# A change to a kernel

A Trainium2 kernel in Tile for eight cores. Each change is traced through the code before it is run; then its result is given, and at the end why.

## The inputs

From the reference program:

~~~python
kernel_name = 'mk_flamingo_gated_d1_seqx_r4_825e32'
~~~

The reference program's inputs, by name, type and shape, before any split over the cores:

~~~text
x: bfloat16 [4, 512, 512]
ctx_1024: bfloat16 [4, 512, 256]
g_xattn: bfloat16 [1]
g_ffn: bfloat16 [1]
L0_xattn_Wq: bfloat16 [128, 256]
L0_xattn_bq: bfloat16 [128]
L0_xattn_Wk: bfloat16 [128, 256]
L0_xattn_bk: bfloat16 [128]
L0_ffn_W_up: bfloat16 [2048, 512]
L0_ffn_W_gate: bfloat16 [2048, 512]
L0_ffn_W_down: bfloat16 [512, 2048]
~~~

## The kernel

This version passes the check below.

~~~python
import concourse.bass as bass
import concourse.tile as tile
from concourse import mybir
from concourse.libnrt import PhysicalAddress, get_dma_mask_from_physical, logical_to_physical_core_id
F32 = mybir.dt.float32
BF16 = mybir.dt.bfloat16
U16 = mybir.dt.uint16
ALU = mybir.AluOpType
ACT = mybir.ActivationFunctionType
AX = mybir.AxisListType
ET = mybir.EngineType
G8 = [list(range(8))]
NW = 2048 * 512
def input_shard_spec():
    b = ("core_a", "core_b")
    e = ("core_a", "core_b", "hbm")
    return {
        "x": (b, "hbm", None),
        "ctx_1024": (b, None, None),
        "L0_ffn_W_up": (e, None),
        "L0_ffn_W_gate": (e, None),
        "L0_ffn_W_down": (None, e),
    }
def kernel(tc, ins, outs):
    with (
        tc.sbuf_pool(name="sb", bufs=1) as sb,
        tc.psum_pool(name="ps", bufs=1) as pp,
        tc.manual_schedule(engines={ET.PE, ET.Activation, ET.DVE, ET.Pool, ET.SP}),
    ):
        _body(tc, ins, outs, sb, pp)
def _body(tc, ins, outs, sb, pp):
    nc = tc.nc
    V, S, PE = nc.vector, nc.scalar, nc.tensor
    out = outs[0][:, :, :].flatten_outer_dims()
    x_in = ins["x"][:, :, :].flatten_outer_dims()
    ctx_in = ins["ctx_1024"][:, :, :].flatten_outer_dims()
    def T(shape, dt, name):
        return sb.tile(shape, dt, name=name)
    def PB(k, shape, dt=F32):
        return pp.tile(shape, dt, name=f"bank{k}", tag=f"bank{k}")
    wraw = T([128, 3, 1024], BF16, "wraw")
    xs = T([128, 2, 512], BF16, "xs")
    cs = T([128, 4, 256], BF16, "cs")
    wqk = T([128, 2, 256], BF16, "wqk")
    bqk = T([128, 2], BF16, "bqk")
    gg = T([128, 2], BF16, "gg")
    nc.sync.dma_start(out=cs[:], in_=ctx_in.rearrange("(t p) c -> p t c", p=128))
    nc.sync.dma_start(out=wqk[:, 0], in_=ins["L0_xattn_Wq"][:, :])
    nc.sync.dma_start(out=wqk[:, 1], in_=ins["L0_xattn_Wk"][:, :])
    nc.sync.dma_start(out=wraw[:, 0].rearrange("p (j d) -> p j d", j=2), in_=ins["L0_ffn_W_up"][:, :].rearrange("(j p) d -> p j d", p=128))
    nc.sync.dma_start(out=wraw[:, 1].rearrange("p (j d) -> p j d", j=2), in_=ins["L0_ffn_W_gate"][:, :].rearrange("(j p) d -> p j d", p=128))
    nc.sync.dma_start(out=xs[:], in_=x_in.rearrange("(t p) d -> p t d", p=128))
    nc.sync.dma_start(out=wraw[:, 2].rearrange("p (t e) -> p t e", t=4), in_=ins["L0_ffn_W_down"][:, :].rearrange("(t p) e -> p t e", p=128))
    S.preload_act_table_set("natural_log_exp_and_others")
    S.dma_start(out=bqk[:, 0:1], in_=ins["L0_xattn_bq"][:].unsqueeze(1))
    S.dma_start(out=bqk[:, 1:2], in_=ins["L0_xattn_bk"][:].unsqueeze(1))
    S.dma_start(out=gg[:, 0:1], in_=ins["g_xattn"][:].unsqueeze(0).to_broadcast([128, 1]))
    S.dma_start(out=gg[:, 1:2], in_=ins["g_ffn"][:].unsqueeze(0).to_broadcast([128, 1]))
    stat_all = T([128, 8, 2], F32, "stat_all")
    stat_d = T([128, 8, 2], F32, "stat_d")
    w_all = [[T([128, 8, 4, 128], BF16, f"w_all{m}{j}") for j in range(2)] for m in range(2)]
    wd_all = [T([128, 8, 512], BF16, f"wd_all{j}") for j in range(2)]
    o_all = [T([128, 8, 256], BF16, f"o_all{k}") for k in range(4)]
    zw = T([128, 128], BF16, "zw")
    nc.vector.memset(zw[:], 0.0)
    with tc.collective(
        replica_groups=G8,
        shared_outs=[stat_all[:], stat_d[:]] + [w_all[m][j][:] for m in range(2) for j in range(2)] + [t[:] for t in wd_all] + [t[:] for t in o_all],
        sems=12,
    ) as cc:
        def bcast(k, dst, src, pat="R p f -> S p R f"):
            n = cc.remote_dma_broadcast_einops(dst, src, remote_sem=cc.sems[k], repeat=pat)
            cc.wait_inc(cc.sems[k], n, acquire=[dst])
        ident = T([128, 128], BF16, "ident")
        V.memset(ident[:], 1.0)
        nc.gpsimd.affine_select(out=ident[:], in_=ident[:], compare_op=ALU.is_equal, fill=0.0, base=0, pattern=[[-1, 128]], channel_multiplier=1)
        onesb = T([128, 128], BF16, "onesb")
        V.memset(onesb[:], 1.0)
        invd = T([128, 128], BF16, "invd")
        V.memset(invd[:], 1.0 / 512)
        ones = T([128, 128], F32, "ones")
        V.memset(ones[:], 1.0)
        pst = T([128, 4], F32, "pst")
        V.memset(pst[:], 0.0)
        c192 = T([128, 1], F32, "c192")
        V.memset(c192[:], 192.0)
        eps = T([128, 1], F32, "eps")
        V.memset(eps[:], 1e-5)
        misc = PB(7, [128, 512])
        wmp = PB(1, [128, 128])
        def warm(n):
            for _ in range(n):
                PE.matmul(wmp[:], zw[:], zw[:], start=True, stop=True)
        warm(23)
        cT = T([128, 2, 512], BF16, "cT")
        pc = [PB(3, [128, 512], BF16), PB(4, [128, 512], BF16)]
        for c in range(2):
            for t in range(4):
                PE.transpose(pc[c][:, t * 128:(t + 1) * 128], cs[:, t, c * 128:(c + 1) * 128], ident[:])
        wqkT = T([128, 2, 2, 128], BF16, "wqkT")
        pw = PB(2, [128, 2, 2, 128], BF16)
        for m in range(2):
            for c in range(2):
                PE.transpose(pw[:, m, c], wqk[:, m, c * 128:(c + 1) * 128], ident[:])
        S.copy(cT[:, 0], pc[0][:])
        bqf = T([128, 2], F32, "bqf")
        V.tensor_copy(bqf[:], bqk[:])
        V.tensor_copy(cT[:, 1], pc[1][:])
        V.tensor_copy(wqkT[:], pw[:])
        tg = T([128, 2], F32, "tg")
        warm(7)
        qkT = T([128, 2, 512], BF16, "qkT")
        pq = [PB(5 + m, [128, 512]) for m in range(2)]
        for m in range(2):
            for c in range(2):
                PE.matmul(pq[m][:], wqkT[:, m, c], cT[:, c], start=(c == 0), stop=(c == 1))
        wabs = T([128, 3, 1024], U16, "wabs")
        wTp = [None] * 3
        def w_abs(m):
            V.tensor_scalar(out=wabs[:, m], in0=wraw[:, m].bitcast(U16), scalar1=0x7FFF, scalar2=None, op0=ALU.bitwise_and)
        def w_transpose(m, bank):
            wTp[m] = PB(bank, [128, 1024], BF16)
            for j in range(2):
                for t in range(4):
                    if m < 2:
                        src = wraw[:, m].rearrange("p (j d) -> p j d", j=2)[:, j, t * 128:(t + 1) * 128]
                    else:
                        src = wraw[:, 2].rearrange("p (t e) -> p t e", t=4)[:, t, j * 128:(j + 1) * 128]
                    PE.transpose(wTp[m][:, (j * 4 + t) * 128:(j * 4 + t + 1) * 128], src, ident[:])
        def w_sum(m):
            for k in range(8):
                PE.matmul(misc[:, m:m + 1], wabs[:, m, k * 128:(k + 1) * 128].bitcast(BF16), onesb[:, 0:1], start=(k == 0), stop=(k == 7))
        w_abs(0)
        w_abs(1)
        w_transpose(0, 0)
        w_sum(0)
        w_sum(1)
        S.activation(out=qkT[:, 0], in_=pq[0][:], func=ACT.Identity, bias=bqf[:, 0:1])
        S.activation(out=tg[:], in_=gg[:], func=ACT.Exp, scale=2.0)
        V.tensor_scalar(out=qkT[:, 1], in0=pq[1][:], scalar1=bqf[:, 1:2], scalar2=None, op0=ALU.add)
        V.tensor_copy(pst[:, 0:2], misc[:, 0:2])
        bcast(0, stat_all[:], pst[:, 0:2])
        V.tensor_scalar(out=tg[:], in0=tg[:], scalar1=1.0, scalar2=None, op0=ALU.add)
        V.reciprocal(tg[:], tg[:])
        V.tensor_scalar(out=tg[:], in0=tg[:], scalar1=-2.0, scalar2=1.0, op0=ALU.mult, op1=ALU.add)
        xsq = T([128, 512], BF16, "xsq")
        ssq = T([128, 2], F32, "ssq")
        for t in range(2):
            S.activation(out=xsq[:], in_=xs[:, t], func=ACT.Square, accum_out=ssq[:, t:t + 1])
        warm(6)
        P = T([128, 4, 512], BF16, "P")
        PT = T([128, 4, 512], BF16, "PT")
        nmx = T([128, 4], F32, "nmx")
        Z = T([128, 4], F32, "Z")
        dc = T([128, 4], F32, "dc")
        dcb = T([128, 4], BF16, "dcb")
        D = T([128, 4, 128], BF16, "D")
        pe = [None] * 4
        def energy(i):
            pe[i] = PB(3 + i, [128, 512])
            PE.matmul(pe[i][:], qkT[:, 0, i * 128:(i + 1) * 128], qkT[:, 1], start=True, stop=True)
        def rowmax(i):
            V.tensor_reduce(out=nmx[:, i:i + 1], in_=pe[i][:], axis=AX.X, op=ALU.max, negate=True)
        def expo(i):
            S.activation(out=P[:, i], in_=pe[i][:], func=ACT.Exp, bias=nmx[:, i:i + 1], accum_out=Z[:, i:i + 1])
        def recip(i):
            V.reciprocal(dc[:, i:i + 1], Z[:, i:i + 1])
        def diag(i):
            V.tensor_scalar(out=D[:, i], in0=ident[:], scalar1=dc[:, i:i + 1], scalar2=tg[:, 0:1], op0=ALU.mult, op1=ALU.mult)
            nc.gpsimd.tensor_scalar(out=dcb[:, i:i + 1], in0=dc[:, i:i + 1], scalar1=tg[:, 0:1], scalar2=1.0 / 512, op0=ALU.mult, op1=ALU.mult)
        def ptrans(i):
            pt = PB(3 + i, [128, 4, 128])
            for j in range(4):
                PE.matmul(pt[:, j], P[:, i, j * 128:(j + 1) * 128], D[:, i], start=True, stop=True)
            return pt
        def pcol(i):
            for j in range(4):
                PE.matmul(misc[:, 64 + j * 4 + i:65 + j * 4 + i], P[:, i, j * 128:(j + 1) * 128], dcb[:, i:i + 1], start=True, stop=True)
        def pevac(i, pt, eng):
            if eng is V:
                V.tensor_copy(PT[:, :, i * 128:(i + 1) * 128], pt[:])
            else:
                S.copy(PT[:, :, i * 128:(i + 1) * 128], pt[:])
        scl = T([128, 4], F32, "scl")
        inv = T([128, 4], F32, "inv")
        qa = [T([128, 512], BF16, f"qa{k}") for k in range(6)]
        qw = [T([128, 512], BF16, f"qw{k}") for k in range(6)]
        def q_round(m, j, eng):
            k = m * 2 + j
            src = wTp[m][:, j * 512:(j + 1) * 512]
            if eng is V:
                V.tensor_scalar(out=qa[k][:], in0=src, scalar1=inv[:, m:m + 1], scalar2=192.0, op0=ALU.mult, op1=ALU.add)
            else:
                S.activation(out=qa[k][:], in_=src, func=ACT.Identity, scale=inv[:, m:m + 1], bias=c192[:])
        def q_clip(m, j):
            k = m * 2 + j
            V.tensor_scalar(out=qa[k][:], in0=qa[k][:], scalar1=193.0, scalar2=191.0, op0=ALU.min, op1=ALU.max)
        def q_send(m, j):
            k = m * 2 + j
            V.tensor_scalar(out=qw[k][:], in0=qa[k][:], scalar1=192.0, scalar2=None, op0=ALU.subtract)
            dst = wd_all[j][:] if m == 2 else w_all[m][j][:].rearrange("p r t e -> p r (t e)")
            bcast(2 + k, dst, qw[k][:])
        for i in range(4):
            energy(i)
        rowmax(0)
        rowmax(1)
        expo(0)
        expo(1)
        PE.matmul(misc[:, 8:24], ones[:], stat_all[:].rearrange("p r f -> p (r f)"), start=True, stop=True)
        pxt = PB(2, [128, 4, 256], BF16)
        for t in range(2):
            for j in range(4):
                PE.transpose(pxt[:, j, t * 128:(t + 1) * 128], xs[:, t, j * 128:(j + 1) * 128], ident[:])
        rowmax(2)
        V.tensor_reduce(out=scl[:, 0:2], in_=misc[:, 8:24].rearrange("p (r f) -> p f r", r=8), axis=AX.X, op=ALU.add)
        expo(2)
        rowmax(3)
        V.tensor_scalar(out=scl[:, 0:2], in0=scl[:, 0:2], scalar1=1.0 / NW, scalar2=1e-8, op0=ALU.mult, op1=ALU.add)
        recip(0)
        V.reciprocal(inv[:, 0:2], scl[:, 0:2])
        expo(3)
        recip(1)
        q_round(0, 0, V)
        diag(0)
        q_clip(0, 0)
        diag(1)
        q_send(0, 0)
        recip(2)
        warm(16)
        pt0 = ptrans(0)
        pcol(0)
        pt1 = ptrans(1)
        pcol(1)
        xT = T([128, 4, 256], BF16, "xT")
        S.copy(xT[:], pxt[:])
        pevac(0, pt0, S)
        diag(2)
        recip(3)
        pt2 = ptrans(2)
        pcol(2)
        pevac(2, pt2, S)
        pevac(1, pt1, V)
        diag(3)
        pt3 = ptrans(3)
        pcol(3)
        mx = T([128, 2], F32, "mx")
        mxb = T([128, 2], BF16, "mxb")
        var = T([128, 2], F32, "var")
        lv = T([128, 2], F32, "lv")
        sd = T([128, 2], F32, "sd")
        R1 = T([128, 2], F32, "R1")
        e2 = T([128, 2], F32, "e2")
        ml = T([128, 2], F32, "ml")
        Ds = T([128, 2, 128], BF16, "Ds")
        De = T([128, 2, 128], BF16, "De")
        for t in range(2):
            for j in range(4):
                PE.matmul(misc[:, 128 + t:129 + t], xT[:, j, t * 128:(t + 1) * 128], invd[:, 0:1], start=(j == 0), stop=(j == 3))
        V.tensor_copy(mx[:], misc[:, 128:130])
        abb = T([128, 4], BF16, "abb")
        with nc.allow_low_precision("bf16 like the probabilities themselves"):
            V.tensor_reduce(out=abb[:], in_=misc[:, 64:80].rearrange("p (j i) -> p j i", i=4), axis=AX.X, op=ALU.add)
        V.tensor_tensor(out=var[:], in0=mx[:], in1=mx[:], op=ALU.mult)
        V.tensor_copy(mxb[:], mx[:])
        V.scalar_tensor_tensor(out=var[:], in0=ssq[:], scalar=1.0 / 512, in1=var[:], op0=ALU.mult, op1=ALU.subtract)
        pevac(3, pt3, V)
        S.activation(out=lv[:], in_=var[:], func=ACT.Ln, bias=eps[:])
        S.activation(out=sd[:], in_=lv[:], func=ACT.Exp, scale=0.5)
        for t in range(2):
            S.activation(out=Ds[:, t], in_=ident[:], func=ACT.Copy, scale=sd[:, t:t + 1])
        S.activation(out=R1[:], in_=lv[:], func=ACT.Exp, scale=-0.5)
        x2T = [None] * 4
        def xmix(i):
            x2T[i] = PB(3 + i, [128, 256])
            for j in range(4):
                PE.matmul(x2T[i][:], PT[:, j, i * 128:(i + 1) * 128], xT[:, j], start=(j == 0), stop=False)
        def xadd(i):
            for t in range(2):
                PE.matmul(x2T[i][:, t * 128:(t + 1) * 128], xs[:, t, i * 128:(i + 1) * 128], Ds[:, t], start=False, stop=(t == 1))
        xmix(0)
        pM = PB(2, [128, 256])
        for j in range(4):
            PE.matmul(pM[:], abb[:, j:j + 1].to_broadcast([128, 128]), xT[:, j], start=(j == 0), stop=False)
        xmix(1)
        xmix(2)
        for t in range(2):
            PE.matmul(pM[:, t * 128:(t + 1) * 128], mxb[:, t:t + 1].to_broadcast([128, 128]), Ds[:, t], start=False, stop=(t == 1))
        for i in range(3):
            xadd(i)
        w_transpose(1, 1)
        xmix(3)
        xadd(3)
        mean = T([128, 256], F32, "mean")
        S.copy(mean[:], pM[:])
        hT = T([128, 4, 256], BF16, "hT")
        sq = T([128, 4, 256], BF16, "sq")
        q_round(1, 0, V)
        V.tensor_scalar(out=e2[:], in0=var[:], scalar1=1e-5, scalar2=1e-5, op0=ALU.add, op1=ALU.mult)
        q_clip(1, 0)
        w_abs(2)
        q_send(1, 0)
        q_round(0, 1, V)
        w_transpose(2, 0)
        w_sum(2)
        for i in range(4):
            V.tensor_tensor(out=hT[:, i], in0=x2T[i][:], in1=mean[:], op=ALU.subtract)
            S.activation(out=sq[:, i], in_=hT[:, i], func=ACT.Square)
        for t in range(2):
            V.tensor_scalar(out=De[:, t], in0=ident[:], scalar1=e2[:, t:t + 1], scalar2=None, op0=ALU.mult)
        V.tensor_copy(pst[:, 2:3], misc[:, 2:3])
        bcast(1, stat_d[:], pst[:, 2:4])
        q_clip(0, 1)
        q_round(1, 1, V)
        q_send(0, 1)
        q_clip(1, 1)
        V.tensor_scalar(out=ml[:], in0=mx[:], scalar1=tg[:, 0:1], scalar2=None, op0=ALU.mult)
        q_send(1, 1)
        def proj(m, j, r2, bank):
            b = PB(bank, [128, 2, 256])
            for u in range(2):
                for t in range(4):
                    PE.matmul(b[:, u], w_all[m][j][:, r2 * 2 + u, t], hT[:, t], start=(t == 0), stop=(t == 3))
            return b
        ups = [proj(0, 0, 0, 3)]
        pv = PB(7, [128, 512])
        for j in range(4):
            PE.matmul(pv[:, 0:256], invd[:], sq[:, j], start=(j == 0), stop=False)
        for t in range(2):
            PE.matmul(pv[:, t * 128:(t + 1) * 128], onesb[:], De[:, t], start=False, stop=(t == 1))
        for t in range(2):
            for j in range(4):
                PE.matmul(pv[:, 256 + t:257 + t], sq[:, j, t * 128:(t + 1) * 128], invd[:, 0:1], start=(j == 0), stop=False)
            PE.matmul(pv[:, 256 + t:257 + t], De[:, t], onesb[:, 0:1], start=False, stop=True)
            for j in range(4):
                PE.matmul(pv[:, 258 + t:259 + t], xT[:, j, t * 128:(t + 1) * 128], abb[:, j:j + 1], start=(j == 0), stop=(j == 3))
        Rx = T([128, 258], F32, "Rx")
        R = Rx[:, 0:256]
        Rl = Rx[:, 256:258]
        S.activation(out=Rx[:], in_=pv[:, 0:258], func=ACT.Ln)
        S.activation(out=Rx[:], in_=Rx[:], func=ACT.Exp, scale=-0.5)
        S.preload_act_table_set("silu_and_others")
        V.tensor_tensor(out=ml[:], in0=pv[:, 258:260], in1=ml[:], op=ALU.subtract)
        V.tensor_tensor(out=ml[:], in0=ml[:], in1=R1[:], op=ALU.mult)
        V.tensor_tensor(out=ml[:], in0=ml[:], in1=mx[:], op=ALU.add)
        hid = T([128, 2, 8, 256], BF16, "hid")
        def flat(a):
            return a.rearrange("p a b -> p (a b)")
        def upscale(pu):
            su = sb.tile([128, 2, 256], F32, name="su", tag="su", bufs=3)
            V.tensor_tensor(out=su[:], in0=pu[:], in1=R.unsqueeze(1).to_broadcast([128, 2, 256]), op=ALU.mult)
            sl = sb.tile([128, 512], F32, name="sl", tag="sl", bufs=4)
            S.activation(out=sl[:], in_=flat(su[:]), func=ACT.Silu, scale=scl[:, 0:1])
            return sl
        def gated(j, r2, sl, pg):
            V.tensor_tensor(out=flat(hid[:, j, r2 * 2:r2 * 2 + 2]), in0=sl[:], in1=flat(pg[:]), op=ALU.mult)
        ups.append(proj(0, 0, 1, 4))
        ups.append(proj(0, 0, 2, 5))
        ups.append(proj(0, 0, 3, 6))
        sls = [upscale(u) for u in ups[:3]]
        gs = [proj(1, 0, 0, 1)]
        gated(0, 0, sls[0], gs[0])
        sls.append(upscale(ups[3]))
        gs.append(proj(1, 0, 1, 2))
        gated(0, 1, sls[1], gs[1])
        gs.append(proj(1, 0, 2, 3))
        gated(0, 2, sls[2], gs[2])
        PE.matmul(pv[:, 272:288], ones[:], stat_d[:].rearrange("p r f -> p (r f)"), start=True, stop=True)
        V.tensor_reduce(out=scl[:, 2:3], in_=pv[:, 272:288].rearrange("p (r f) -> p f r", r=8)[:, 0:1], axis=AX.X, op=ALU.add)
        V.tensor_scalar(out=scl[:, 2:3], in0=scl[:, 2:3], scalar1=1.0 / NW, scalar2=1e-8, op0=ALU.mult, op1=ALU.add)
        V.reciprocal(inv[:, 2:3], scl[:, 2:3])
        for j in range(2):
            q_round(2, j, V)
            q_clip(2, j)
            q_send(2, j)
        gs.append(proj(1, 0, 3, 4))
        gated(0, 3, sls[3], gs[3])
        cf = T([128, 2], F32, "cf")
        V.tensor_scalar(out=cf[:], in0=Rl, scalar1=scl[:, 1:2], scalar2=scl[:, 2:3], op0=ALU.mult, op1=ALU.mult)
        V.tensor_scalar(out=cf[:], in0=cf[:], scalar1=tg[:, 1:2], scalar2=None, op0=ALU.mult)
        pu = proj(0, 1, 0, 5)
        sl = upscale(pu)
        pg = proj(1, 1, 0, 6)
        gated(1, 0, sl, pg)
        x2 = T([128, 2, 512], F32, "x2")
        ph = PB(1, [128, 2, 512], BF16)
        for t in range(2):
            for i in range(4):
                PE.transpose(ph[:, t, i * 128:(i + 1) * 128], hT[:, i, t * 128:(t + 1) * 128], ident[:])
        for t in range(2):
            S.activation(out=x2[:, t], in_=ph[:, t], func=ACT.Identity, scale=R1[:, t:t + 1], bias=ml[:, t:t + 1])
        order = [2, 3, 4, 5, 6, 0]
        for r2 in range(1, 4):
            pu = proj(0, 1, r2, order[2 * r2 - 2])
            sl = upscale(pu)
            pg = proj(1, 1, r2, order[2 * r2 - 1])
            gated(1, r2, sl, pg)
        om = T([128, 2, 512], BF16, "om")
        for t in range(2):
            for c in range(2):
                po = PB([1, 2, 3, 4][t * 2 + c], [128, 256])
                cc_ = slice(c * 256, (c + 1) * 256)
                for j in range(2):
                    for r in range(8):
                        PE.matmul(po[:], hid[:, j, r, t * 128:(t + 1) * 128], wd_all[j][:, r, cc_], start=(j == 0 and r == 0), stop=(j == 1 and r == 7))
                V.scalar_tensor_tensor(out=om[:, t, cc_], in0=po[:], scalar=cf[:, t:t + 1], in1=x2[:, t, cc_], op0=ALU.mult, op1=ALU.add)
        outv = out.rearrange("(r t p) d -> t p r d", r=8, t=2)
        for arm in tc.SwitchCoreId([ET.Pool, ET.SP], n=256):
            rank = arm.logical % 8
            phys = [logical_to_physical_core_id(arm.logical - rank + r, arm.node_id_4, trn_type="TRN2") for r in range(8)]
            dst = PhysicalAddress.from_phys(phys[0])
            mask = [get_dma_mask_from_physical(p, phys[0]) for p in phys]
            total = sum(bin(m).count("1") for m in mask[1:])
            for t in range(2):
                for c in range(2):
                    cc_ = slice(c * 256, (c + 1) * 256)
                    k = t * 2 + c
                    if rank:
                        cc.remote_dma(
                            o_all[k][:, rank],
                            om[:, t, cc_],
                            remote_sem=cc.sems[8 + k],
                            pid=dst.pnc,
                            routing_id=dst.rid,
                            dma_engine_mask=mask[rank],
                        )
                    else:
                        nc.sync.dma_start(out=outv[t][:, 0, cc_], in_=om[:, t, cc_])
                        cc.wait_inc(cc.sems[8 + k], total, acquire=[o_all[k][:]])
                        nc.sync.dma_start(out=outv[t][:, 1:8, cc_], in_=o_all[k][:, 1:8])
~~~

## The check

Each version is built for the chip and then run in the instruction-level simulator with its race detector on. The run must end, and the outputs must be finite and agree with the reference within bounds. A version can fail by a data race, a semaphore race, a deadlock, NaN or inf, wrong values, a read of memory that it has not written, or a refusal by the build. The simulator fills memory that was never written with NaN and refuses most reads of bytes that still belong to an earlier tile. Tile gives a tile its slot at its first write; tiles of one tag take their slots in the order in which the code first writes them, while other ready work may be reordered; a deadlock over slots is found when the kernel is built.

## Change 1, to the kernel above

~~~diff
--- before.py
+++ after.py
@@ -45,17 +45,17 @@
     bqk = T([128, 2], BF16, "bqk")
     gg = T([128, 2], BF16, "gg")
     nc.sync.dma_start(out=cs[:], in_=ctx_in.rearrange("(t p) c -> p t c", p=128))
+    nc.sync.dma_start(out=wqk[:, 1], in_=ins["L0_xattn_Wk"][:, :])
     nc.sync.dma_start(out=wqk[:, 0], in_=ins["L0_xattn_Wq"][:, :])
-    nc.sync.dma_start(out=wqk[:, 1], in_=ins["L0_xattn_Wk"][:, :])
     nc.sync.dma_start(out=wraw[:, 0].rearrange("p (j d) -> p j d", j=2), in_=ins["L0_ffn_W_up"][:, :].rearrange("(j p) d -> p j d", p=128))
+    nc.sync.dma_start(out=bqk[:, 0:1], in_=ins["L0_xattn_bq"][:].unsqueeze(1))
+    nc.sync.dma_start(out=bqk[:, 1:2], in_=ins["L0_xattn_bk"][:].unsqueeze(1))
+    nc.sync.dma_start(out=xs[:], in_=x_in.rearrange("(t p) d -> p t d", p=128))
     nc.sync.dma_start(out=wraw[:, 1].rearrange("p (j d) -> p j d", j=2), in_=ins["L0_ffn_W_gate"][:, :].rearrange("(j p) d -> p j d", p=128))
-    nc.sync.dma_start(out=xs[:], in_=x_in.rearrange("(t p) d -> p t d", p=128))
+    nc.sync.dma_start(out=gg[:, 0:1], in_=ins["g_xattn"][:].unsqueeze(0).to_broadcast([128, 1]))
+    nc.sync.dma_start(out=gg[:, 1:2], in_=ins["g_ffn"][:].unsqueeze(0).to_broadcast([128, 1]))
     nc.sync.dma_start(out=wraw[:, 2].rearrange("p (t e) -> p t e", t=4), in_=ins["L0_ffn_W_down"][:, :].rearrange("(t p) e -> p t e", p=128))
     S.preload_act_table_set("natural_log_exp_and_others")
-    S.dma_start(out=bqk[:, 0:1], in_=ins["L0_xattn_bq"][:].unsqueeze(1))
-    S.dma_start(out=bqk[:, 1:2], in_=ins["L0_xattn_bk"][:].unsqueeze(1))
-    S.dma_start(out=gg[:, 0:1], in_=ins["g_xattn"][:].unsqueeze(0).to_broadcast([128, 1]))
-    S.dma_start(out=gg[:, 1:2], in_=ins["g_ffn"][:].unsqueeze(0).to_broadcast([128, 1]))
     stat_all = T([128, 8, 2], F32, "stat_all")
     stat_d = T([128, 8, 2], F32, "stat_d")
     w_all = [[T([128, 8, 4, 128], BF16, f"w_all{m}{j}") for j in range(2)] for m in range(2)]
@@ -86,7 +86,6 @@
         V.memset(c192[:], 192.0)
         eps = T([128, 1], F32, "eps")
         V.memset(eps[:], 1e-5)
-        misc = PB(7, [128, 512])
         wmp = PB(1, [128, 128])
         def warm(n):
             for _ in range(n):
@@ -98,22 +97,25 @@
             for t in range(4):
                 PE.transpose(pc[c][:, t * 128:(t + 1) * 128], cs[:, t, c * 128:(c + 1) * 128], ident[:])
         wqkT = T([128, 2, 2, 128], BF16, "wqkT")
-        pw = PB(2, [128, 2, 2, 128], BF16)
-        for m in range(2):
+        pw = [PB(2, [128, 2, 128], BF16), PB(7, [128, 2, 128], BF16)]
+        for m in (1, 0):
             for c in range(2):
-                PE.transpose(pw[:, m, c], wqk[:, m, c * 128:(c + 1) * 128], ident[:])
+                PE.transpose(pw[m][:, c], wqk[:, m, c * 128:(c + 1) * 128], ident[:])
         S.copy(cT[:, 0], pc[0][:])
+        V.tensor_copy(cT[:, 1], pc[1][:])
+        S.copy(wqkT[:, 1], pw[1][:])
+        V.tensor_copy(wqkT[:, 0], pw[0][:])
         bqf = T([128, 2], F32, "bqf")
         V.tensor_copy(bqf[:], bqk[:])
-        V.tensor_copy(cT[:, 1], pc[1][:])
-        V.tensor_copy(wqkT[:], pw[:])
         tg = T([128, 2], F32, "tg")
-        warm(7)
+        warm(6)
+        B = [5, 6, 3, 4]
         qkT = T([128, 2, 512], BF16, "qkT")
-        pq = [PB(5 + m, [128, 512]) for m in range(2)]
-        for m in range(2):
-            for c in range(2):
-                PE.matmul(pq[m][:], wqkT[:, m, c], cT[:, c], start=(c == 0), stop=(c == 1))
+        pq = [[PB(B[2 - 2 * m + n], [128, 256]) for n in range(2)] for m in range(2)]
+        for m in (1, 0):
+            for n in range(2):
+                for c in range(2):
+                    PE.matmul(pq[m][n][:], wqkT[:, m, c], cT[:, c, n * 256:(n + 1) * 256], start=(c == 0), stop=(c == 1))
         wabs = T([128, 3, 1024], U16, "wabs")
         wTp = [None] * 3
         def w_abs(m):
@@ -131,23 +133,17 @@
             for k in range(8):
                 PE.matmul(misc[:, m:m + 1], wabs[:, m, k * 128:(k + 1) * 128].bitcast(BF16), onesb[:, 0:1], start=(k == 0), stop=(k == 7))
         w_abs(0)
-        w_abs(1)
         w_transpose(0, 0)
+        for m in (1, 0):
+            S.activation(out=qkT[:, m, 0:256], in_=pq[m][0][:], func=ACT.Identity, bias=bqf[:, m:m + 1])
+            V.tensor_scalar(out=qkT[:, m, 256:512], in0=pq[m][1][:], scalar1=bqf[:, m:m + 1], scalar2=None, op0=ALU.add)
+        misc = PB(7, [128, 512])
         w_sum(0)
-        w_sum(1)
-        S.activation(out=qkT[:, 0], in_=pq[0][:], func=ACT.Identity, bias=bqf[:, 0:1])
-        S.activation(out=tg[:], in_=gg[:], func=ACT.Exp, scale=2.0)
-        V.tensor_scalar(out=qkT[:, 1], in0=pq[1][:], scalar1=bqf[:, 1:2], scalar2=None, op0=ALU.add)
-        V.tensor_copy(pst[:, 0:2], misc[:, 0:2])
-        bcast(0, stat_all[:], pst[:, 0:2])
-        V.tensor_scalar(out=tg[:], in0=tg[:], scalar1=1.0, scalar2=None, op0=ALU.add)
-        V.reciprocal(tg[:], tg[:])
-        V.tensor_scalar(out=tg[:], in0=tg[:], scalar1=-2.0, scalar2=1.0, op0=ALU.mult, op1=ALU.add)
         xsq = T([128, 512], BF16, "xsq")
         ssq = T([128, 2], F32, "ssq")
-        for t in range(2):
-            S.activation(out=xsq[:], in_=xs[:, t], func=ACT.Square, accum_out=ssq[:, t:t + 1])
-        warm(6)
+        S.activation(out=xsq[:], in_=xs[:, 0], func=ACT.Square, accum_out=ssq[:, 0:1])
+        w_abs(1)
+        warm(4)
         P = T([128, 4, 512], BF16, "P")
         PT = T([128, 4, 512], BF16, "PT")
         nmx = T([128, 4], F32, "nmx")
@@ -157,7 +153,7 @@
         D = T([128, 4, 128], BF16, "D")
         pe = [None] * 4
         def energy(i):
-            pe[i] = PB(3 + i, [128, 512])
+            pe[i] = PB(B[i], [128, 512])
             PE.matmul(pe[i][:], qkT[:, 0, i * 128:(i + 1) * 128], qkT[:, 1], start=True, stop=True)
         def rowmax(i):
             V.tensor_reduce(out=nmx[:, i:i + 1], in_=pe[i][:], axis=AX.X, op=ALU.max, negate=True)
@@ -169,7 +165,7 @@
             V.tensor_scalar(out=D[:, i], in0=ident[:], scalar1=dc[:, i:i + 1], scalar2=tg[:, 0:1], op0=ALU.mult, op1=ALU.mult)
             nc.gpsimd.tensor_scalar(out=dcb[:, i:i + 1], in0=dc[:, i:i + 1], scalar1=tg[:, 0:1], scalar2=1.0 / 512, op0=ALU.mult, op1=ALU.mult)
         def ptrans(i):
-            pt = PB(3 + i, [128, 4, 128])
+            pt = PB(B[i], [128, 4, 128])
             for j in range(4):
                 PE.matmul(pt[:, j], P[:, i, j * 128:(j + 1) * 128], D[:, i], start=True, stop=True)
             return pt
@@ -202,47 +198,44 @@
             bcast(2 + k, dst, qw[k][:])
         for i in range(4):
             energy(i)
+        w_sum(1)
+        S.activation(out=tg[:], in_=gg[:], func=ACT.Exp, scale=2.0)
+        S.activation(out=xsq[:], in_=xs[:, 1], func=ACT.Square, accum_out=ssq[:, 1:2])
         rowmax(0)
+        V.tensor_copy(pst[:, 0:2], misc[:, 0:2])
+        bcast(0, stat_all[:], pst[:, 0:2])
+        expo(0)
+        pxt = PB(2, [128, 4, 256], BF16)
+        for t in range(2):
+            for j in range(4):
+                PE.transpose(pxt[:, j, t * 128:(t + 1) * 128], xs[:, t, j * 128:(j + 1) * 128], ident[:])
+        w_transpose(1, 1)
+        PE.matmul(misc[:, 8:24], ones[:], stat_all[:].rearrange("p r f -> p (r f)"), start=True, stop=True)
         rowmax(1)
-        expo(0)
+        V.tensor_scalar(out=tg[:], in0=tg[:], scalar1=1.0, scalar2=None, op0=ALU.add)
         expo(1)
-        PE.matmul(misc[:, 8:24], ones[:], stat_all[:].rearrange("p r f -> p (r f)"), start=True, stop=True)
-        pxt = PB(2, [128, 4, 256], BF16)
-        for t in range(2):
-            for j in range(4):
-                PE.transpose(pxt[:, j, t * 128:(t + 1) * 128], xs[:, t, j * 128:(j + 1) * 128], ident[:])
         rowmax(2)
+        V.reciprocal(tg[:], tg[:])
+        recip(0)
+        expo(2)
+        V.tensor_scalar(out=tg[:], in0=tg[:], scalar1=-2.0, scalar2=1.0, op0=ALU.mult, op1=ALU.add)
+        rowmax(3)
         V.tensor_reduce(out=scl[:, 0:2], in_=misc[:, 8:24].rearrange("p (r f) -> p f r", r=8), axis=AX.X, op=ALU.add)
-        expo(2)
-        rowmax(3)
+        diag(0)
+        pt0 = ptrans(0)
         V.tensor_scalar(out=scl[:, 0:2], in0=scl[:, 0:2], scalar1=1.0 / NW, scalar2=1e-8, op0=ALU.mult, op1=ALU.add)
-        recip(0)
+        recip(1)
         V.reciprocal(inv[:, 0:2], scl[:, 0:2])
         expo(3)
-        recip(1)
+        xT = T([128, 4, 256], BF16, "xT")
+        diag(1)
+        V.tensor_copy(xT[:], pxt[:])
+        pt1 = ptrans(1)
         q_round(0, 0, V)
-        diag(0)
-        q_clip(0, 0)
-        diag(1)
-        q_send(0, 0)
         recip(2)
-        warm(16)
-        pt0 = ptrans(0)
-        pcol(0)
-        pt1 = ptrans(1)
-        pcol(1)
-        xT = T([128, 4, 256], BF16, "xT")
-        S.copy(xT[:], pxt[:])
-        pevac(0, pt0, S)
-        diag(2)
-        recip(3)
-        pt2 = ptrans(2)
-        pcol(2)
-        pevac(2, pt2, S)
-        pevac(1, pt1, V)
-        diag(3)
-        pt3 = ptrans(3)
-        pcol(3)
+        for t in range(2):
+            for j in range(4):
+                PE.matmul(misc[:, 128 + t:129 + t], xT[:, j, t * 128:(t + 1) * 128], invd[:, 0:1], start=(j == 0), stop=(j == 3))
         mx = T([128, 2], F32, "mx")
         mxb = T([128, 2], BF16, "mxb")
         var = T([128, 2], F32, "var")
@@ -253,67 +246,72 @@
         ml = T([128, 2], F32, "ml")
         Ds = T([128, 2, 128], BF16, "Ds")
         De = T([128, 2, 128], BF16, "De")
-        for t in range(2):
-            for j in range(4):
-                PE.matmul(misc[:, 128 + t:129 + t], xT[:, j, t * 128:(t + 1) * 128], invd[:, 0:1], start=(j == 0), stop=(j == 3))
+        q_clip(0, 0)
+        diag(2)
+        q_send(0, 0)
+        pt2 = ptrans(2)
         V.tensor_copy(mx[:], misc[:, 128:130])
+        recip(3)
+        V.tensor_tensor(out=var[:], in0=mx[:], in1=mx[:], op=ALU.mult)
+        diag(3)
+        V.scalar_tensor_tensor(out=var[:], in0=ssq[:], scalar=1.0 / 512, in1=var[:], op0=ALU.mult, op1=ALU.subtract)
+        V.tensor_copy(mxb[:], mx[:])
+        pevac(0, pt0, S)
+        S.activation(out=lv[:], in_=var[:], func=ACT.Ln, bias=eps[:])
+        S.activation(out=sd[:], in_=lv[:], func=ACT.Exp, scale=0.5)
+        pevac(1, pt1, S)
+        pevac(2, pt2, S)
+        x2T = [None] * 2
+        def xmix(i):
+            if i % 2 == 0:
+                x2T[i // 2] = PB(B[i // 2], [128, 2, 256])
+            o = x2T[i // 2][:, i % 2]
+            for j in range(4):
+                PE.matmul(o, PT[:, j, i * 128:(i + 1) * 128], xT[:, j], start=(j == 0), stop=False)
+            for t in range(2):
+                PE.matmul(o[:, t * 128:(t + 1) * 128], xs[:, t, i * 128:(i + 1) * 128], Ds[:, t], start=False, stop=(t == 1))
+        pt3 = ptrans(3)
+        pevac(3, pt3, S)
+        for t in range(2):
+            V.tensor_scalar(out=Ds[:, t], in0=ident[:], scalar1=sd[:, t:t + 1], scalar2=None, op0=ALU.mult)
+        q_round(1, 0, V)
+        xmix(0)
+        for i in range(4):
+            pcol(i)
         abb = T([128, 4], BF16, "abb")
         with nc.allow_low_precision("bf16 like the probabilities themselves"):
             V.tensor_reduce(out=abb[:], in_=misc[:, 64:80].rearrange("p (j i) -> p j i", i=4), axis=AX.X, op=ALU.add)
-        V.tensor_tensor(out=var[:], in0=mx[:], in1=mx[:], op=ALU.mult)
-        V.tensor_copy(mxb[:], mx[:])
-        V.scalar_tensor_tensor(out=var[:], in0=ssq[:], scalar=1.0 / 512, in1=var[:], op0=ALU.mult, op1=ALU.subtract)
-        pevac(3, pt3, V)
-        S.activation(out=lv[:], in_=var[:], func=ACT.Ln, bias=eps[:])
-        S.activation(out=sd[:], in_=lv[:], func=ACT.Exp, scale=0.5)
-        for t in range(2):
-            S.activation(out=Ds[:, t], in_=ident[:], func=ACT.Copy, scale=sd[:, t:t + 1])
-        S.activation(out=R1[:], in_=lv[:], func=ACT.Exp, scale=-0.5)
-        x2T = [None] * 4
-        def xmix(i):
-            x2T[i] = PB(3 + i, [128, 256])
-            for j in range(4):
-                PE.matmul(x2T[i][:], PT[:, j, i * 128:(i + 1) * 128], xT[:, j], start=(j == 0), stop=False)
-        def xadd(i):
-            for t in range(2):
-                PE.matmul(x2T[i][:, t * 128:(t + 1) * 128], xs[:, t, i * 128:(i + 1) * 128], Ds[:, t], start=False, stop=(t == 1))
-        xmix(0)
+        q_clip(1, 0)
+        V.tensor_scalar(out=e2[:], in0=var[:], scalar1=1e-5, scalar2=1e-5, op0=ALU.add, op1=ALU.mult)
+        q_send(1, 0)
+        w_abs(2)
+        xmix(1)
         pM = PB(2, [128, 256])
         for j in range(4):
             PE.matmul(pM[:], abb[:, j:j + 1].to_broadcast([128, 128]), xT[:, j], start=(j == 0), stop=False)
-        xmix(1)
-        xmix(2)
         for t in range(2):
             PE.matmul(pM[:, t * 128:(t + 1) * 128], mxb[:, t:t + 1].to_broadcast([128, 128]), Ds[:, t], start=False, stop=(t == 1))
-        for i in range(3):
-            xadd(i)
-        w_transpose(1, 1)
-        xmix(3)
-        xadd(3)
         mean = T([128, 256], F32, "mean")
         S.copy(mean[:], pM[:])
+        xmix(2)
+        xmix(3)
+        w_sum(2)
         hT = T([128, 4, 256], BF16, "hT")
         sq = T([128, 4, 256], BF16, "sq")
-        q_round(1, 0, V)
-        V.tensor_scalar(out=e2[:], in0=var[:], scalar1=1e-5, scalar2=1e-5, op0=ALU.add, op1=ALU.mult)
-        q_clip(1, 0)
-        w_abs(2)
-        q_send(1, 0)
-        q_round(0, 1, V)
-        w_transpose(2, 0)
-        w_sum(2)
+        for t in range(2):
+            V.tensor_scalar(out=De[:, t], in0=ident[:], scalar1=e2[:, t:t + 1], scalar2=None, op0=ALU.mult)
         for i in range(4):
-            V.tensor_tensor(out=hT[:, i], in0=x2T[i][:], in1=mean[:], op=ALU.subtract)
+            V.tensor_tensor(out=hT[:, i], in0=x2T[i // 2][:, i % 2], in1=mean[:], op=ALU.subtract)
             S.activation(out=sq[:, i], in_=hT[:, i], func=ACT.Square)
-        for t in range(2):
-            V.tensor_scalar(out=De[:, t], in0=ident[:], scalar1=e2[:, t:t + 1], scalar2=None, op0=ALU.mult)
+        S.activation(out=R1[:], in_=lv[:], func=ACT.Exp, scale=-0.5)
         V.tensor_copy(pst[:, 2:3], misc[:, 2:3])
         bcast(1, stat_d[:], pst[:, 2:4])
+        q_round(0, 1, V)
+        V.tensor_scalar(out=ml[:], in0=mx[:], scalar1=tg[:, 0:1], scalar2=None, op0=ALU.mult)
         q_clip(0, 1)
         q_round(1, 1, V)
         q_send(0, 1)
         q_clip(1, 1)
-        V.tensor_scalar(out=ml[:], in0=mx[:], scalar1=tg[:, 0:1], scalar2=None, op0=ALU.mult)
         q_send(1, 1)
         def proj(m, j, r2, bank):
             b = PB(bank, [128, 2, 256])
@@ -321,7 +319,11 @@
                 for t in range(4):
                     PE.matmul(b[:, u], w_all[m][j][:, r2 * 2 + u, t], hT[:, t], start=(t == 0), stop=(t == 3))
             return b
-        ups = [proj(0, 0, 0, 3)]
+        ups = [PB(B[2], [128, 2, 256]), PB(B[3], [128, 2, 256])]
+        for u in range(2):
+            for t in range(4):
+                for r2 in range(2):
+                    PE.matmul(ups[r2][:, u], w_all[0][0][:, r2 * 2 + u, t], hT[:, t], start=(t == 0), stop=(t == 3))
         pv = PB(7, [128, 512])
         for j in range(4):
             PE.matmul(pv[:, 0:256], invd[:], sq[:, j], start=(j == 0), stop=False)
@@ -353,16 +355,16 @@
             return sl
         def gated(j, r2, sl, pg):
             V.tensor_tensor(out=flat(hid[:, j, r2 * 2:r2 * 2 + 2]), in0=sl[:], in1=flat(pg[:]), op=ALU.mult)
-        ups.append(proj(0, 0, 1, 4))
-        ups.append(proj(0, 0, 2, 5))
-        ups.append(proj(0, 0, 3, 6))
+        ups.append(proj(0, 0, 2, B[0]))
+        ups.append(proj(0, 0, 3, B[1]))
+        w_transpose(2, 0)
         sls = [upscale(u) for u in ups[:3]]
         gs = [proj(1, 0, 0, 1)]
         gated(0, 0, sls[0], gs[0])
         sls.append(upscale(ups[3]))
         gs.append(proj(1, 0, 1, 2))
         gated(0, 1, sls[1], gs[1])
-        gs.append(proj(1, 0, 2, 3))
+        gs.append(proj(1, 0, 2, B[2]))
         gated(0, 2, sls[2], gs[2])
         PE.matmul(pv[:, 272:288], ones[:], stat_d[:].rearrange("p r f -> p (r f)"), start=True, stop=True)
         V.tensor_reduce(out=scl[:, 2:3], in_=pv[:, 272:288].rearrange("p (r f) -> p f r", r=8)[:, 0:1], axis=AX.X, op=ALU.add)
@@ -372,14 +374,14 @@
             q_round(2, j, V)
             q_clip(2, j)
             q_send(2, j)
-        gs.append(proj(1, 0, 3, 4))
+        gs.append(proj(1, 0, 3, B[3]))
         gated(0, 3, sls[3], gs[3])
         cf = T([128, 2], F32, "cf")
         V.tensor_scalar(out=cf[:], in0=Rl, scalar1=scl[:, 1:2], scalar2=scl[:, 2:3], op0=ALU.mult, op1=ALU.mult)
         V.tensor_scalar(out=cf[:], in0=cf[:], scalar1=tg[:, 1:2], scalar2=None, op0=ALU.mult)
-        pu = proj(0, 1, 0, 5)
+        pu = proj(0, 1, 0, B[0])
         sl = upscale(pu)
-        pg = proj(1, 1, 0, 6)
+        pg = proj(1, 1, 0, B[1])
         gated(1, 0, sl, pg)
         x2 = T([128, 2, 512], F32, "x2")
         ph = PB(1, [128, 2, 512], BF16)
~~~

### Trace

1. The diff, hunk by hunk.
   - Loads: `wqk[:, 1]` goes before `wqk[:, 0]`. The four `bqk`/`gg` loads move from the ACT queue to SP, and `xs` goes before the gate weight.
   - Setup: `misc = PB(7, ...)` moves later. `pw` becomes two tiles, banks 2 and 7. `wqkT` is evacuated per half by ACT and DVE.
   - q/k: `B = [5, 6, 3, 4]`; `pq` becomes four `[128, 256]` tiles; `qkT` is filled in quarters.
   - `w_abs(1)`, `w_sum(1)`, the `tg` chain, the second Square and `bcast(0, ...)` move. `warm(6)` becomes `warm(4)`, and `warm(16)` goes.
   - `energy`/`ptrans` use `B[i]`. `w_transpose(1, 1)`, `pxt`, the `xT` copy, `pcol`, `Ds`, `R1` and `De` move.
   - `x2T` becomes two `[128, 2, 256]` tiles, with `xadd` folded into `xmix`.
   - The first two up projections interleave over two tiles. `w_transpose(2, 0)` moves after the last two, and later `proj` calls take banks from `B`.

2. Loads. `bqk` is written by two SP loads and read by `V.tensor_copy(bqf[:], bqk[:])`. `gg` is read by the `tg` Exp. Both loads stand before these reads in the code, and Tile derives the waits from the tile accesses. SP may issue plain DMAs: no cast occurs, since `bqk` and `gg` keep their dtype and source. The source of `gg` repeats, which a source may do. Each DMA has at most a few descriptors per partition, far below 65,535 per engine. Both `wqk` halves are still loaded.

3. Bank 7 at the start. `pw[1]` is `[128, 2, 128]` BF16, 512 bytes per partition. Two transposes write it, and `S.copy(wqkT[:, 1], pw[1][:])` reads it. Does `misc` collide with it? `misc = PB(7, [128, 512])` comes later, and its first write is `w_sum(0)`, after that copy. `w_sum` names `misc` through its enclosing function and is called only after the assignment, so no unbound name arises. Bank 2: `pw[0]` is read by `V.tensor_copy(wqkT[:, 0], pw[0][:])`; `pxt` follows after the energies. Each transpose output is 128 contiguous BF16 elements starting on a word boundary. This closes.

4. `pq` by hand. For m=1, `B[2 - 2 * m + n]` gives B[0], B[1] = 5, 6; for m=0 it gives B[2], B[3] = 3, 4. Banks 3 and 4 held `pc[0]` and `pc[1]`, whose readers, the two `cT` copies, come earlier in the code. Creation order (m=0 first) differs from write order (m=1 first), but each is a different tag. Each tile has one two-step group, start at c=0, stop at c=1, contiguous in its bank. The output, 256 fp32 columns, fits a bank. The four evacuations cover columns 0:256 and 256:512 of `qkT` for both m, so `energy(i)` reads a fully written `qkT[:, 1]`.

5. Could an energy tile overwrite a live `pq`? `energy(0..3)` takes banks 5, 6, 3, 4, whose previous readers are the four evacuations, all earlier. `ptrans(0)` takes bank 5 after `rowmax(0)` and `expo(0)`; `ptrans(1)` takes 6 after `expo(1)`; `ptrans(2)` takes 3 after `expo(2)`; `ptrans(3)` takes 4 after `rowmax(3)` and `expo(3)`. No old reader follows a new first write, so no slot cycle forms.

6. Softmax operands, in code order. `rowmax(0)` precedes `expo(0)`, 1 precedes 1, and so on. `recip(0)` follows `expo(0)`, `recip(1)` follows `expo(1)`, `recip(2)` follows `expo(2)`, `recip(3)` follows `expo(3)`. The `tg` chain is Exp, add 1, reciprocal, then `scalar1=-2.0, scalar2=1.0`, complete before `diag(0)`. Every `diag(i)`, with the Pool write of `dcb`, precedes the loop `for i in range(4): pcol(i)`. `P` is never rewritten, so the late `pcol` reads valid data. All 16 columns 64..79 are written before `abb`.

7. Statistics. `w_abs(0)`/`w_sum(0)` and `w_abs(1)`/`w_sum(1)` are in order, and the `pst` copy follows `w_sum(1)`. `bcast(0, ...)` then precedes the `ones` matmul on `stat_all`. Is there a circular wait across cores? PE reaches that matmul after `energy`, `w_sum(1)`, `pxt` and `w_transpose(1, 1)`, while the send needs only `w_sum(1)` and `rowmax(0)` behind it on DVE. Every peer can send without the matmul. Broadcast semaphores are used in the order 0, 2, 4, 1, 3, 5, as before, once each with its own `wait_inc`.

8. Groups in `misc`. By the Trainium skill's PSUM page a `first_mm` clears `has_written` over the whole bank on the quadrants that the matmul writes, so open groups that each use `first_mm` must not interleave there. `w_sum(0)`, `w_sum(1)`, the stat matmul, the two 4-step mean groups, the single-step `pcol` and `w_sum(2)` each run to their end before the next starts in bank 7. The data of finished groups is not cleared. This closes.

9. Weight transposes. `wTp[1]` in bank 1 is now first written right after `pxt`. Are there later `warm` calls on `wmp`? The last is `warm(4)`, earlier. Its readers `q_round(1, 0)` and `q_round(1, 1)` both precede `proj(1, 0, 0, 1)`. Bank 0: `q_round(0, 1)` precedes `w_transpose(2, 0)`, and `q_round(2, j)` comes later still; bank 0 returns only at `proj(1, 1, 3, 0)`.

10. `xmix`. i=0: bank 5, columns 0:256; four matmuls, then four `Ds` ones? The loop is `for t in range(2)`, so two, each onto 128 of the 256 columns with `start=False`, whose bits the first matmul set. i=1: same tile, columns 256:512, `start=(j == 0)`. That clears the bank's bits, yet group 0 is finished, and no later matmul adds to its columns. i=2, 3: bank 6 likewise. `pevac(0)` and `pevac(1)` precede the first writes. DVE reads both halves only after `xmix(3)`. `Ds` is written on DVE from `ident` and fp32 `sd`, both in SBUF, before `xmix(0)`. `sd` follows `lv`, which follows `var`, which follows both `ssq` columns.

11. `mean`, `hT`, `De`, `R1`. `pM` takes bank 2 after `V.tensor_copy(xT[:], pxt[:])`. The `hT` subtraction has one PSUM input, `x2T`, and one SBUF input, `mean`. `e2` precedes `De`. `R1` reads `lv` before `preload_act_table_set("silu_and_others")` and before its uses in `ml` and `x2`. `w_abs(2)` precedes `w_sum(2)`, which precedes the `pst[:, 2:3]` copy; `pv` takes bank 7 after that copy.

12. Interleaved `ups`. For u=0, t=0, r2 = 0, 1: start in bank 3, then start in bank 4. For t=1..3 both accumulate. Do the starts clear each other? The zero region is one bank, and the two groups sit in different banks. At u=1, u=0 is finished in both. Indices `r2 * 2 + u` match `proj`. `pevac(2)` and `pevac(3)` freed banks 3 and 4.

13. Remaining banks. `proj(0, 0, 2, 5)` and `proj(0, 0, 3, 6)` follow the `hT` reads. `proj(1, 0, 2, 3)` and `proj(1, 0, 3, 4)` follow `upscale(ups[0])` and `upscale(ups[1])`. `proj(0, 1, 0, 5)` and `proj(1, 1, 0, 6)` follow the upscales of `ups[2]` and `ups[3]`. The `su`/`sl` sequence is unaltered. SBUF size does not grow: the tile list is the same.

14. Weighing. No fault remains from the places followed. The riskiest new access is the second half of `x2T`, whose start clears the bank shared with the first; it closes because `xmix` now finishes the `Ds` matmuls within itself, `stop=(t == 1)`, before the next start. What stays open is accuracy, though the arithmetic and dtypes are unchanged apart from the engine doing some copies. The forecast is a pass.

Verdict before the run: it passes the check (chance of passing: 90 in 100).

### Result

The version passed the check.

## Why change 1 passed

A near version read memory that it had not written, or went out of bounds:

~~~text
concourse.bass_interp.WorkerFailure: Worker process crashed during simulation: 1 (exit code 1), 2 (exit code 1), 3 (exit code 1), 4 (exit code 1), 5 (exit code 1), 6 (exit code 1), 7 (exit code 1), 8 (exit code 1)
Worker 1 raised RuntimeError: Attempt to read data for psum tensor bank7_235 (id: 11) accessed memory that's potentially conflicting with
- bank7_189 (line 40, id: 5)
(The other workers' errors are in this exception's `raised`, and on stderr.)
~~~

From that version to this one:

~~~diff
--- before.py
+++ after.py
@@ -276,4 +276,7 @@
             V.tensor_scalar(out=Ds[:, t], in0=ident[:], scalar1=sd[:, t:t + 1], scalar2=None, op0=ALU.mult)
         q_round(1, 0, V)
+        xmix(0)
+        for i in range(4):
+            pcol(i)
         abb = T([128, 4], BF16, "abb")
         with nc.allow_low_precision("bf16 like the probabilities themselves"):
@@ -283,7 +286,4 @@
         q_send(1, 0)
         w_abs(2)
-        xmix(0)
-        for i in range(4):
-            pcol(i)
         xmix(1)
         pM = PB(2, [128, 256])
~~~

The rule comes from the check as given: most reads of bytes that still belong to an earlier tile are refused.

The riskiest spot is bank 7, which change 1 gives first to `pw[1]` and then to `misc`. `pw[1]`, `[128, 2, 128]` BF16, spans bytes 0 to 511 of each partition. The `abb` reduction reads `misc[:, 64:80]`, fp32, bytes 256 to 319, inside that span. Only the four `pcol(i)` calls write those columns (j = 0 to 3, i = 0 to 3: 16 columns). Here `for i in range(4): pcol(i)` stands before the `abb` reduction, so Tile makes it wait for all 16 writes.

In the near version `xmix(0)` and that loop came after the reduction. The read then had no earlier `misc` writer in those columns. The message fits: counted in the order the code creates them, `pw[1]` is the fifth PSUM tile and `misc` the eleventh, which agrees with the ids 5 and 11. So `bank7_235`, `misc`, is read where `bank7_189`, `pw[1]`, still owns bytes. The other `misc` reads follow their writers: columns 0:2 and 2:3 after `w_sum`, 8:24 after the `ones` matmul, 128:130 after the mean groups.

In the kernel before the change, `pcol(3)` also preceded the reduction, and `misc` was bank 7's first tile.

The trace in hindsight. The forecast was right. Step 6 decided it: "All 16 columns 64..79 are written before `abb`", which is the order the near version broke. Step 3 supplied the other half, the handover of bank 7 from `pw[1]` to `misc`, but did not join the two by bytes.

Step 7 is incomplete in "the send needs only `w_sum(1)` and `rowmax(0)`": `V.tensor_copy(pst[:, 0:2], misc[:, 0:2])` also reads column 0 from `w_sum(0)`, which PE runs before `w_sum(1)`. The conclusion stands, since both precede the stat matmul. Its list of broadcast semaphores also leaves out 6 and 7, which `q_send(2, j)` uses last in both versions.

The pass settles step 14's doubt about accuracy in the simulator; no chip run is shown.

To carry over. When a change moves a producer group across its reader, or puts an earlier tile into the reader's PSUM bank, list for each column range read the writers that precede it in code order, and compare bytes with the earlier tile.
